# A change to a kernel

A Trainium2 kernel in Tile. Each change is traced through the code before it is run; then its result is given, and at the end why.

## The inputs

From the reference program:

~~~python
kernel_name = 'mk_conv_preact_d2_conv_nchw64_e1c7c7'
def setup_inputs(seed: int = 0):
    np.random.seed(seed)
    _w = jnp.asarray
    def _rec_inputs():
        import jax
        import jax.numpy as jnp
        _gk = jax.random.key(seed)
        x = -0.0006537 + 1.001 * jax.random.normal(jax.random.fold_in(_gk, 1), (4, 64, 96, 96), jnp.float32)
        return x
    x = _rec_inputs()
    def _L0_conv_setup():
        import jax, jax.numpy as jnp
        import numpy as np
        key = jax.random.key(seed)
        ks = jax.random.split(key, 10)
        B, C, H, W = (4, 64, 96, 96)
        C8 = C // 8
        R = C // 16
        s = 0.05
        return {'x': jax.random.normal(ks[0], (B, C, H, W), dtype=jnp.float32), 'wq': jax.random.normal(ks[1], (C8, C), dtype=jnp.float32) * s, 'bq': jnp.zeros((C8,), dtype=jnp.float32), 'wk': jax.random.normal(ks[2], (C8, C), dtype=jnp.float32) * s, 'bk': jnp.zeros((C8,), dtype=jnp.float32), 'wv': jax.random.normal(ks[3], (C, C), dtype=jnp.float32) * s, 'bv': jnp.zeros((C,), dtype=jnp.float32), 'ca_w1': jax.random.normal(ks[4], (R, C), dtype=jnp.float32) * s, 'ca_w2': jax.random.normal(ks[5], (C, R), dtype=jnp.float32) * s}
    _L0_conv_all = _L0_conv_setup()
    _L0_conv_in = {k: v for k, v in _L0_conv_all.items() if k in ('wq', 'bq', 'wk', 'bk', 'wv', 'bv', 'ca_w1', 'ca_w2', )}
    del _L0_conv_all
    def _L1_conv_setup():
        import jax, jax.numpy as jnp
        import numpy as np
        key = jax.random.key(seed)
        ks = jax.random.split(key, 5)
        B, C_in, C_out, H, W, k = (16, 64, 64, 256, 256, 16)
        scale = 1.0 / (C_in * C_out)
        return {'u': jax.random.normal(ks[0], (B, C_in, H, W), dtype=jnp.float32), 'W_pos_re': scale * jax.random.normal(ks[1], (C_in, C_out, k, k), dtype=jnp.float32), 'W_pos_im': scale * jax.random.normal(ks[2], (C_in, C_out, k, k), dtype=jnp.float32), 'W_neg_re': scale * jax.random.normal(ks[3], (C_in, C_out, k, k), dtype=jnp.float32), 'W_neg_im': scale * jax.random.normal(ks[4], (C_in, C_out, k, k), dtype=jnp.float32)}
    _L1_conv_all = _L1_conv_setup()
    _L1_conv_in = {k: v for k, v in _L1_conv_all.items() if k in ('W_pos_re', 'W_pos_im', 'W_neg_re', 'W_neg_im', )}
    del _L1_conv_all
    return {
        "x": x,
        "L0_conv_wq": _L0_conv_in["wq"],
        "L0_conv_bq": _L0_conv_in["bq"],
        "L0_conv_wk": _L0_conv_in["wk"],
        "L0_conv_bk": _L0_conv_in["bk"],
        "L0_conv_wv": _L0_conv_in["wv"],
        "L0_conv_bv": _L0_conv_in["bv"],
        "L0_conv_ca_w1": _L0_conv_in["ca_w1"],
        "L0_conv_ca_w2": _L0_conv_in["ca_w2"],
        "L1_conv_W_pos_re": _L1_conv_in["W_pos_re"],
        "L1_conv_W_pos_im": _L1_conv_in["W_pos_im"],
        "L1_conv_W_neg_re": _L1_conv_in["W_neg_re"],
        "L1_conv_W_neg_im": _L1_conv_in["W_neg_im"],
    }
~~~

## The kernel

This version passes the check below. Parts that the changes do not touch are left out, as marked.

~~~python
from contextlib import ExitStack
import concourse.bass as bass
import concourse.tile as tile
from concourse import mybir
from concourse._compat import with_exitstack
F32 = mybir.dt.float32
F32R = mybir.dt.float32r
AF = mybir.ActivationFunctionType
ALU = mybir.AluOpType
AX = mybir.AxisListType
PSUM = bass.MemoryType.PSUM
P = 128
B, C, H, W = 4, 64, 96, 96
N = H * W
NPAIR = B // 2
C8 = C // 8
R = C // 16
KW = 16
KH = 32
NB = 512
NBLK = N // NB
NCH = N // P
TILES = 2 * NCH
SIZE, HEAD = 7, 3
DIRECT = 7
AHEAD = 6 * SIZE
ALL = NPAIR * NBLK * TILES
ENGINES = {mybir.EngineType.PE, mybir.EngineType.Activation, mybir.EngineType.DVE}
LAG = 8
SIDE = 4
U = KH * KW * 4
UPAD = 4 * SIDE
STRIP = 8 * W
SQ = 32
NSQ = H // SQ
NSTRIP = N // STRIP
ADDED = (6, 8, 10)
GN_EPS = 1e-5
QK = 4 * C8
FIRST = {"wq": P, "wk": P, "wv": P + QK, "pav": P, "bq": 1, "bk": 1, "low": 2, "nhalf": 1,
         "bv": P, "bqk": QK}
SECOND = {"w1": 2 * R, "w2": P, "ident": P, "fw": 2 * KW, "fh": 4 * KH, "gh": 2 * H, "gw": 4 * W}
PLACE, _at = {}, 0
for _name, _n in {**FIRST, **SECOND}.items():
    PLACE[_name] = slice(_at, _at + _n)
    _at += _n
NCONST = _at
NFIRST = sum(FIRST.values())
NSLOT = 6
NLATE = 3 * NSQ * P
@with_exitstack
def tile_kernel(ctx: ExitStack, tc: tile.TileContext, x, cst, late, spec, out):
# ... lines 53 to 55 left out
    const = ctx.enter_context(tc.tile_pool(name="const", bufs=1))
    xpool = ctx.enter_context(tc.tile_pool(name="xpool", bufs=1))
    small = ctx.enter_context(tc.tile_pool(name="small", bufs=2))
    dram = ctx.enter_context(tc.tile_pool(name="dram", bufs=1, space=bass.MemoryType.DRAM))
    cs = const.tile([P, NCONST], F32, tag="cs", name="cs")
    xs = []
    for p in range(NPAIR):
        xt = xpool.tile([P, N], F32, tag=f"x{p}", name=f"x{p}")
        for s in range(9):
            cols = bass.ts(s, N // 9)
            queue = nc.scalar if p == 0 and s % 2 else nc.sync
            queue.dma_start(xt[:, cols], xf[bass.ts(p, P), cols])
        if p == 0:
# ... lines 69 to 71 left out
    vT = xpool.tile([P, NCH, P], F32, tag="vT", name="vT")
    def named(name, rows=P):
        return cs[:rows, PLACE[name]]
    pav, nhalf, low_sb, ident = named("pav"), named("nhalf"), named("low"), named("ident")
    turn = [0]
    def evacuate(dst, src):
        turn[0] ^= 1
        if turn[0]:
            nc.vector.tensor_copy(dst, src)
        else:
            nc.scalar.copy(dst, src)
    def group_stats(stats, bank, name):
        mv = small.tile([P, 2], F32, tag=f"mv_{name}", name=f"mv_{name}", bufs=1)
        mr = small.tile([P, 2], F32, tag=f"mr_{name}", name=f"mr_{name}")
        t = small.tile([P, 1], F32, tag="t", name=f"t_{name}")
        def first():
            nc.vector.bn_aggr(mv, stats.rearrange("p s k -> p (s k)"))
        def second():
            pm = bank(f"pm_{name}")
            nc.tensor.matmul(pm[:, 0:1], pav, mv[:, 0:1], start=True, stop=True)
            nc.vector.tensor_copy(mr[:, 0:1], pm[:, 0:1])
            d = small.tile([P, 1], F32, tag="d", name=f"d_{name}")
            nc.vector.tensor_tensor(d, mv[:, 0:1], mr[:, 0:1], ALU.subtract)
            nc.vector.scalar_tensor_tensor(t, d, d, mv[:, 1:2], ALU.mult, ALU.add)
        def third():
            pv = bank(f"pv_{name}")
            last = nc.tensor.matmul(pv[:, 0:1], pav, t, start=True, stop=True)
            ve = small.tile([P, 1], F32, tag="ve", name=f"ve_{name}")
            nc.vector.tensor_scalar(ve, pv[:, 0:1], GN_EPS, None, ALU.add)
            nc.gpsimd.tensor_tensor(mr[:, 1:2], ve, nhalf, ALU.pow)
            return last
        return mr, [first, second, third], mv
    def normalize(dst, src, mr):
        nc.vector.tensor_scalar(dst, src, mr[:, 0:1], mr[:, 1:2], ALU.subtract, ALU.mult)
    class Layer1:
        def __init__(self, p, gate, bank, move, queues):
            self.p, self.gate, self.bank, self.move, self.queues = p, gate, bank, move, queues
            self.vd = dram.tile([KH, 32, KW * C], F32, tag=f"vd{p}", name=f"vd_{p}")
            self.vt = None
        def combine(self, s, old):
            cols = bass.ts(s, STRIP)
            nc.vector.scalar_tensor_tensor(xs[self.p][:, cols], xs[self.p][:, cols], self.gate,
                                           old, ALU.mult, ALU.add)
        def spread(self, mr):
            p = self.p
            self.rs = small.tile([P, 3, 2], F32, tag="rs", name=f"rs_{p}")
# ... lines 118 to 124 left out
            m = small.tile([P, 2], F32, tag="m", name=f"m_{p}")
# ... lines 126 to 129 left out
        def constant_mode(self):
            for part in range(2):
                rows = bass.ts(part, C)
                at = self.ut[rows, 2 * part:2 * part + 2]
                nc.vector.tensor_tensor(at, at, self.rs[rows, 2, :], ALU.add)
# ... lines 135 to 176 left out
    class Hidden(Layer1):
        def __init__(self, p, gate, bank, move, work):
            super().__init__(p, gate, bank, move, (nc.sync,) * 3)
            self.work = work
            self.stats = small.tile([P, 2 * NSTRIP, 6], F32, tag="stats1", name=f"stats1_{p}")
            self.olds, self.xts, self.ah = {}, {}, None
            self.xd = dram.tile([NSTRIP, P, STRIP], F32, tag=f"xd{p}", name=f"xd_{p}")
            self.ad = dram.tile([H, 2 * KW, P], F32, tag=f"ad{p}", name=f"ad_{p}")
            self.zd = dram.tile([H, 2 * KW, 2, C], F32, tag=f"zd{p}", name=f"zd_{p}")
        def more_room(self):
            room = self.work.tile([P, 2 * KW * P], F32, tag="ah", name=f"room_{self.p}")
            rooms = [room[:, bass.ts(i, KW * C)] for i in range(4)]
            self.wts = (self.wts + rooms[:3]) * (KH // 8)
            self.place_of_vt = lambda: rooms[3]
        def fetch(self, s):
            p = self.p
            self.olds[s] = self.work.tile([P, STRIP], F32, tag="old", bufs=2, name=f"old_{p}_{s}")
            nc.sync.dma_start(self.olds[s], xf[bass.ts(p, P), bass.ts(s, STRIP)])
        def result(self, s, x1d):
            cols, old = bass.ts(s, STRIP), self.olds[s]
            if s + 1 < NSTRIP:
                self.fetch(s + 1)
            self.combine(s, old)
            nc.sync.dma_start(x1d[:, cols], xs[self.p][:, cols])
            nc.vector.transpose(old, xs[self.p][:, cols])
            nc.sync.dma_start(self.xd[s], old)
            for i in (2 * s, 2 * s + 1):
                nc.vector.bn_stats(self.stats[:, i, :], xs[self.p][:, bass.ts(i, STRIP // 2)])
        def turned(self, s):
            self.xts[s] = self.work.tile([W, STRIP // W * P], F32, tag="xT", bufs=2,
                                         name=f"xT_{self.p}_{s}")
            for n in range(NSQ):
                nc.sync.dma_start(
                    self.xts[s][bass.ts(n, SQ), :].rearrange("w (h k c) -> w h k c", k=4, c=SQ),
                    self.xd[s].rearrange("(k w) (h n c) -> n w h k c", k=4, n=NSQ, c=SQ)[n])
        def stats_steps(self):
            mr, steps, _ = group_stats(self.stats, self.bank, f"l1_{self.p}")
            return steps + [lambda: self.spread(mr)]
        def along_w(self, m):
# ... lines 216 to 220 left out
            ae = self.work.tile([P, NB], F32, tag="ae", bufs=2, name=f"ae_{self.p}_{m}")
            self.move(ae, pa)
            if self.ah is None:
                self.ah = self.work.tile([P, 2 * KW * P], F32, tag="ah", name=f"ah_{self.p}")
# ... lines 225 to 231 left out
        def along_h(self, b):
# ... lines 233 to 245 left out
            t = self.work.tile([P, NB], F32, tag="ae", bufs=2, name=f"t_{self.p}_{b}")
# ... lines 247 to 254 left out
        def weights(self, rows):
            for h in rows:
                nc.sync.dma_start(self.wts[h], spec[h])
        def back_h(self, e, half, b):
            first = e * KW + half * (KW // 2)
            ks, rows = slice(first, first + KW // 2), bass.ts(b, 2 * KH)
            pz = self.bank(f"pz_{self.p}_{b}_{e}_{half}")
            nc.tensor.matmul(pz[:H, :], named("gh")[rows, bass.ts(e, H)],
                             self.vt[rows, bass.ts(half, KW // 2 * C)], start=True, stop=True)
            zt = self.work.tile([P, NB], F32, tag="ae", bufs=2, name=f"zt_{self.p}_{b}_{first}")
            self.move(zt[:H, :], pz[:H, :])
            nc.sync.dma_start(self.zd[:, ks, b, :],
                                     zt[:H, :].rearrange("h (k o) -> h k o", o=C))
            if b == 1:
                for j in range(4):
                    nc.sync.dma_start(
                        self.z[32 * j + first:32 * j + first + KW // 2, :, :],
                        self.zd[j::4, ks, :, :].rearrange("h k b o -> k h (b o)"))
        def back_w(self, i, x1d):
            s = i // 2
            cols = bass.ts(s, STRIP)
            if i % 2 == 0:
                self.old = self.work.tile([P, STRIP], F32, tag="old", bufs=2,
                                          name=f"x1_{self.p}_{s}")
                nc.sync.dma_start(self.old, x1d[:, cols])
            py = self.bank(f"py_{self.p}_{i}")
            for b in range(2):
                nc.tensor.matmul(py[bass.ts(b, C), :4 * W], self.z[:, i, bass.ts(b, C)],
                                 named("gw"), start=True, stop=True)
            o = self.old[:, bass.ts(i % 2, 4 * W)]
            nc.vector.tensor_tensor(o, py[:, :4 * W], o, ALU.add)
            if i % 2:
                nc.sync.dma_start(outf[bass.ts(self.p, P), cols], self.old)
    with tc.tile_pool(name="work", bufs=1) as work, \
            tc.tile_pool(name="kv", bufs=1) as kvp, \
            tc.tile_pool(name="q", bufs=2) as qp, \
            tc.tile_pool(name="att", bufs=1) as attp, \
            tc.tile_pool(name="ps_s", bufs=1, space=PSUM) as ps_s:
        banks = ps_s.tile([P, 8, NB], F32, tag="banks", name="banks")
        spare = [0]
        at = attp.tile([P, 14, NB], F32, tag="at", name="at")
        kT = kvp.tile([P, NBLK, NB // 2], F32R, tag="kT", name="kT")
        split = [dram.tile([NBLK, QK, 3, NB], F32, tag=f"qk{p}", name=f"qk_{p}") for p in range(NPAIR)]
        def bank_a(name):
            return banks[:, spare[0], :]
        def halves(src, bias, name):
            shape = [P, src.shape[-1]]
            u = qp.tile(shape, F32, tag="turned", name=f"full_{name}")
            h = qp.tile(shape, F32R, tag="t", name=f"high_{name}", bufs=1)
            nc.vector.tensor_scalar(u, src, bias, None, ALU.add)
            nc.vector.tensor_copy(h, u)
            return u, h
        projected = [None]
        attended = [None]
        mark = [None]
        def low_or_high(dst, u, h, is_low):
            mark[0] = nc.vector.scalar_tensor_tensor(dst, h.bitcast(F32), is_low, u,
                                                     ALU.mult, ALU.add)
        def later(step):
            with tc.issue_after(mark[0].ins):
                step()
        def keys(p, s):
            pp = bank_a(f"pk_{p}_{s}")
            for e in range(2):
                cols = bass.ts(e, P // 2)
                projected[0] = nc.tensor.matmul(
                    pp[cols, :NB // 2], named("wk")[:, cols],
                    xs[p][:, bass.ts(2 * s + e, NB // 2)], start=True, stop=True)
            ku, kh = halves(pp[:, :NB // 2], named("bk"), f"k_{p}_{s}")
            low_or_high(kT[:, s, :], ku, kh, low_sb[:, 1:2])
        def values_of(p, s, width=P + QK):
            pp = banks[:, spare[0]:spare[0] + 2, :2 * width].rearrange(
                "p h (a m) -> p h a m", a=2)
            src = xs[p][:, bass.ts(s, NB)].rearrange("p (a m h) -> p a h m", a=2, h=2)
            for h in range(2):
                for a in range(2):
                    for e in range(2):
                        projected[0] = nc.tensor.matmul(
                            pp[bass.ts(e, P // 2), h, a, :], src[:, a, h, bass.ts(e, P // 2)],
                            named("wv")[:, :width], start=True, stop=True)
            def values():
                nc.vector.tensor_tensor(
                    vT[:, 4 * s:4 * s + 4, :].rearrange("p (h a) m -> p h a m", h=2),
                    pp[:, :, :, :P],
                    named("bv").unsqueeze(1).unsqueeze(1).to_broadcast([P, 2, 2, P]), ALU.add)
            if width == P:
                return values()
            u = qp.tile([P, 2, 2, QK], F32, tag="u", name=f"u_{p}_{s}", bufs=1)
            t = qp.tile([P, 3, 2, 2, QK], F32R, tag="t", name=f"t_{p}_{s}", bufs=1)
            nc.vector.tensor_tensor(
                u, pp[:, :, :, P:].rearrange("p h a m -> p a h m"),
                named("bqk").unsqueeze(1).unsqueeze(1).to_broadcast([P, 2, 2, QK]), ALU.add)
            values()
            of = u.rearrange("p a h (b t o) -> p t b (a h) o", b=2, t=2)
            pieces = [(of[:, 1, b].unsqueeze(3).to_broadcast([P, 4, C8, 2]),
                       t[:, b].rearrange("p a h (l o y) -> p l (a h) o y", l=2, y=2))
                      for b in range(2)]
            pieces += [(of[:, 0].rearrange("p b k o -> p k b o"),
                        t[:, 2].rearrange("p a h (b o l) -> p l (a h) b o", b=2, l=2))]
            for whole, to in pieces:
                nc.vector.tensor_copy(to[:, 0], whole)
                nc.vector.tensor_tensor(to[:, 1], whole, to[:, 0].bitcast(F32), ALU.subtract)
            turned = qp.tile([P, 3, 2, NB // 8], F32, tag="turned", name=f"turned_{p}_{s}")
            nc.vector.transpose(turned.rearrange("p k a (m h) -> p (k a) h m", h=2),
                                t.rearrange("p k a h m -> p (k a) h m").bitcast(F32))
            for g in range(4):
                nc.sync.dma_start(
                    split[p][s].rearrange("r k (a g m) -> g r (k a) m", a=2, g=4)[g],
                    turned[bass.ts(g, QK)].rearrange("r k a m -> r (k a) m"))
        def known_keys(p, s):
            for r in range(4):
                nc.sync.dma_start(
                    kT[bass.ts(r, QK), s, :].bitcast(F32),
                    split[p][s][:, r % 2, bass.ts(r // 2, NB // 2)])
        def queries(p, n):
            q = qp.tile([P, NB], F32R, tag="q", name=f"q_{p}_{n}")
            for i in range(8):
                nc.sync.dma_start(
                    q[bass.ts(i, QK // 2), :].bitcast(F32),
                    split[p][n][bass.ts(i // 2 % 2, QK // 2), 2, :])
            return q
        def first_queries():
            pq = bank_a("pq_first")
            projected[0] = nc.tensor.matmul(pq, named("wq"), xs[0][:, :NB], start=True, stop=True)
            qu, qh = at[:, 12, :], at[:, 13, :].bitcast(F32R)
            nc.vector.tensor_scalar(qu, pq, named("bq"), None, ALU.add)
            nc.vector.tensor_copy(qh, qu)
            q = qp.tile([P, NB], F32R, tag="q", name="q_first")
            low_or_high(q, qu, qh, low_sb[:, 0:1])
            return q
        def energies(t):
            for i in range(total[t] - sizes[t], total[t]):
                r = 32 * (i % 4)
                nc.tensor.matmul(banks[:, bank_of(i), :],
                                 kT[r:r + 32, i % TILES // 8, :].rearrange(
                                     "r (m h) -> r h m", h=2)[:, i // 4 % 2],
                                 ask[i // TILES][r:r + 32, :], start=True, stop=True)
        def bank_of(i):
            return order[burst[i]][i - total[burst[i]] + sizes[burst[i]]]
        def parts(t):
            head = heads[t]
            for lo, part in ((0, order[t][:head]), (head, order[t][head:])):
                if part:
                    yield 7 * (t % 2) + lo, min(part), len(part)
        def place(i):
            of, bank, _ = next(p for p in parts(burst[i]) if p[1] <= bank_of(i) < p[1] + p[2])
            return of + bank_of(i) - bank
        def sigmoids(t):
            for of, bank, n in parts(t):
                nc.scalar.activation(at[:, of:of + n, :], banks[:, bank:bank + n, :], AF.Sigmoid)
        def values_times(t):
            h = done[t - 1] if t else 0
            while h < done[t]:
                n = 1 if h % 2 or h + 1 == done[t] else 2
                yield h // 2, slice(h % 2 * NB // 2, (h % 2 + n) * NB // 2)
                h += n
        def attend(items):
            for pair, cols in items:
                n, j = divmod(pair, NCH)
                acc = banks[:, 7 - n % 2 * 7, :]
                for b in range(2):
                    half = slice(b * C, (b + 1) * C)
                    attended[0] = nc.tensor.matmul(
                        acc[half, cols], vT[:, j, half], at[:, place(2 * pair + b), cols],
                        start=(j == 0), stop=(j == NCH - 1 and cols.stop == NB))
                if j == NCH - 1 and cols.stop == NB:
                    p, m = divmod(n, NBLK)
                    blk = xs[p][:, bass.ts(m, NB)]
                    nc.vector.scalar_tensor_tensor(blk, acc, 1.0, blk, ALU.mult, ALU.add,
                                                   accum_out=sums[p][:, m:m + 1])
                    mark[0] = nc.vector.tensor_reduce(maxs[p][:, m:m + 1], blk, AX.X, ALU.max)
        def stats_of(p):
            stats = small.tile([P, NBLK, 6], F32, tag="stats", name=f"stats0_{p}")
            mr, steps, mv = group_stats(stats, bank_a, f"l0_{p}")
            each = [lambda s=s: nc.vector.bn_stats(stats[:, s, :], xs[p][:, bass.ts(s, NB)])
                    for s in range(NBLK)]
            norm = [lambda s=s: normalize(xs[p][:, bass.ts(s, NB)], xs[p][:, bass.ts(s, NB)], mr)
                    for s in range(NBLK)]
            return each + steps, norm, mv
        sums = [small.tile([P, NBLK], F32, tag=f"sums{p}", name=f"sums_{p}") for p in range(2)]
        maxs = [small.tile([P, NBLK], F32, tag=f"maxs{p}", name=f"maxs_{p}") for p in range(2)]
        def after(p):
            f = small.tile([P, 2], F32, tag="f", name=f"f_{p}")
            hid = small.tile([2 * R, 2], F32, tag="hid", name=f"hid_{p}")
            gate = small.tile([P, 1], F32, tag="gate", name=f"gate_{p}")
            def means():
                tot = small.tile([P, 1], F32, tag="tot", name=f"tot_{p}")
                nc.vector.tensor_reduce(tot, sums[p], AX.X, ALU.add)
                nc.vector.tensor_scalar(f[:, 0:1], tot, 1.0 / N, None, ALU.mult)
                nc.vector.tensor_reduce(f[:, 1:2], maxs[p], AX.X, ALU.max)
            def hidden():
                ph = bank_a(f"ph_{p}")
                nc.tensor.matmul(ph[:2 * R, 0:2], named("w1"), f, start=True, stop=True)
                nc.vector.tensor_scalar(hid, ph[:2 * R, 0:2], 0.0, None, ALU.max)
            def gates():
                pg = bank_a(f"pg_{p}")
                projected[0] = nc.tensor.matmul(pg[:, 0:2], named("w2", 2 * R), hid,
                                                start=True, stop=True)
                gsum = small.tile([P, 1], F32, tag="gsum", name=f"gsum_{p}")
                nc.vector.tensor_reduce(gsum, pg[:, 0:2], AX.X, ALU.add)
                nc.scalar.activation(gate, gsum, AF.Sigmoid)
            return gate, [means, hidden, gates], f
        def warm(s, n=NB):
            return nc.tensor.matmul(banks[:, 7, :n], xs[0][:, s * NB:s * NB + P], xs[0][:, s * NB:s * NB + n],
                                    start=True, stop=True)
        each, norm0, _ = stats_of(0)
        for s, step in enumerate(each):
            last = step()
            if s < NBLK:
                warm(s, NB // 2)
        with tc.issue_after(last.ins):
            warm(NBLK - 3)
        def warm_behind():
            with tc.issue_after(projected[0].ins):
                warm(NBLK - 1, NB // 2)
        norm0[0]()
        norm0[1]()
        spare[0] = 2
        keys(0, 0)
        warm_behind()
        spare[0] = 3
        q = first_queries()
        warm_behind()
        spare[0] = 0
        values_of(0, 0, P)
        warm_behind()
        together, alone, ends = {}, {}, {}
        def end(t, step):
            ends.setdefault(t, []).append(step)
        chain, ready, started = [], [0], [0]
        def follow(own, step, wait=1, since=0):
            chain.append((own, step, wait, since))
        early = []
        def fetch():
            held = xpool.tile([P, N], F32, tag="x0", name="w_early")
            early.extend(held[:, bass.ts(i, KW * C)] for i in range(9))
            for i, w in enumerate(early):
                nc.gpsimd.dma_start(w, spec[NSLOT + i])
        def second_layer(first):
            gate, steps, _ = after(0)
            end(first + 1, steps[0])
            for step in steps[1:]:
                follow(True, step, 2)
            l1 = Hidden(0, gate, bank_a, lambda dst, src: nc.vector.tensor_copy(dst, src), work)
            x1d = dram.tile([P, N], F32, tag="x1", name="x1d")
            end(first + 3, lambda: l1.fetch(0))
            for s in range(NSTRIP):
                end(first + 7 + 6 * s, lambda s=s: l1.result(s, x1d))
                end(first + 9 + 6 * s, lambda s=s: l1.turned(s))
            for m in range(H // 16):
                follow(True, lambda m=m: l1.along_w(m), 1, 22 + 12 * m)
            stats = l1.stats_steps()
            follow(None, stats[0])
            for step in stats[1:]:
                follow(True, step, 2)
            def workspace():
                ws = xpool.tile([P, N], F32, tag="x0", name="ws")
                l1.ut = ws[:, :U + UPAD]
                rows = [ws[:, U + UPAD + KW * C * i:U + UPAD + KW * C * (i + 1)]
                        for i in range(6)]
                l1.wts = rows[:5]
                l1.vms = [rows[5]] * (KH // 4)
                l1.z = ws[:, U + UPAD:U + UPAD + 3072].rearrange("q (h m) -> q h m", m=P)
                l1.weights(range(5))
            def more_room():
                l1.more_room()
                l1.weights(range(5, 8))
                l1.constant_mode()
            def mixing(q, half):
                l1.mix(q, half)
                if half and q + 2 < KH // 4:
                    l1.weights(range(4 * q + 8, 4 * q + 12))
            follow(None, workspace)
            for b in range(2):
                follow(True, lambda b=b: l1.along_h(b), 2)
            follow(None, more_room)
            for q in range(KH // 4):
                for half in range(2):
                    follow(True, lambda q=q, half=half: mixing(q, half), 2)
            for i in range(8):
                follow(True, lambda i=i: l1.back_h(i // 4, i // 2 % 2, i % 2), 2 if i else 7)
            for i in range(H // 4):
                follow(False, lambda i=i: l1.back_w(i, x1d), 2 if i else 9)
            follow(None, fetch, 30)
        each, norm1, mv1 = stats_of(1)
        again = vT.rearrange("p j m -> p (j m)")
        kept = [TILES * (NPAIR * NBLK - 1) + 2 * (STRIP // P) * (s + 1) for s in range(NSTRIP)]
        ask, asked, known, valued, normal, renewed, again_at = {0: q}, 1, 2, 2, 3, 0, 0
        heads = [HEAD]
        sizes, total, order, done, block, edges = [5], [5], [list(range(2, 7))], [], [], set()
        way = 1
        together[-1] = [None]
        while len(done) < len(sizes):
            t, was = len(done), done[-1] if done else 0
            n = max(1, -(-was // TILES))
            edge = TILES * n
            crossing = edge < min(ALL, total[t] - 1)
            block.append(n if crossing else n - 1)
            if crossing:
                edges.add(t)
                for i in range(4):
                    if n >= 10 and 4 * (n - 10) + i < NBLK:
                        end(t + 2 + i, norm1[4 * (n - 10) + i])
                    if 4 * (n - 1) + i <= NBLK:
                        end(t + 2 + i, each[4 * (n - 1) + i])
                if n in (6, 7):
                    alone[t + 3] = each[NBLK + n - 5]
                if n == NBLK:
                    second_layer(t)
                    ready[0] = started[0] = t
            elif total[t] < ALL:
                steps = together.setdefault(t, [])
                if known < DIRECT and known <= (total[t] + 2 * SIZE - 1) // 8:
                    steps.append((1, lambda s=known: keys(0, s)))
                    known += 1
                while (valued < min(NBLK, (total[t] + 4 * SIZE - 1) // 8 + 1)
                       and sum(n for n, _ in steps) <= 2):
                    steps.append((2, lambda s=valued: values_of(0, s)))
                    if valued >= DIRECT:
                        end(t, lambda s=valued: known_keys(0, s))
                    valued += 1
                while normal < min(NBLK, valued + 2):
                    end(t, norm0[normal])
                    normal += 1
                if renewed < NBLK and was >= TILES * (NBLK - 1) + 8 * (renewed + 1):
                    steps.append((2, lambda s=renewed: values_of(1, s)))
                    end(t, lambda s=renewed: known_keys(1, s))
                    renewed += 1
                if asked < NPAIR * NBLK and total[t] + AHEAD >= TILES * asked:
                    end(t, lambda n=asked: ask.update({n: queries(n // NBLK, n % NBLK)}))
                    asked += 1
                while chain and not steps and t not in alone:
                    own, step, wait, since = chain[0]
                    if t < max(ready[0] + wait, started[0] + since):
                        break
                    if own:
                        alone[t] = step
                    elif own is None:
                        end(t, step)
                    else:
                        steps.append((1, step))
                    ready[0] = t
                    chain.pop(0)
            if total[t] == ALL:
                done.append(ALL)
                break
            few = crossing or t in alone
            free = range(1, 7) if few else range(7) if block[t] % 2 == 0 else range(1, 8)
            if crossing:
                way = 1 if n % 2 else -1
            elif together.get(t - 1):
                way = -way
            heads.append(max(HEAD, sum(size for size, _ in together.get(t, ()))))
            order.append(list(free)[::way][:ALL - total[t]])
            sizes.append(len(order[-1]))
            total.append(total[t] + sizes[-1])
            to = was + sizes[-1]
            if to > total[t] - to % 2:
                to = max(total[-1] - LAG, min(to, total[t] - total[t] % 2))
            done.append(max(edge + 2, to) if crossing else min(edge, to))
            while again_at < NSTRIP and done[t] >= kept[again_at]:
                end(t, lambda s=again_at: nc.sync.dma_start(
                    again[:, bass.ts(s, STRIP)], xf[bass.ts(1, P), bass.ts(s, STRIP)]))
                again_at += 1
        T = len(sizes)
        for s in range(again_at, NSTRIP):
            end(T - 1, lambda s=s: nc.sync.dma_start(
                again[:, bass.ts(s, STRIP)], xf[bass.ts(1, P), bass.ts(s, STRIP)]))
        burst = [t for t, size in enumerate(sizes) for _ in range(size)]
        assert not chain and renewed == NBLK and asked == NPAIR * NBLK
        energies(0)
        sigmoids(0)
        later(norm0[2])
        spare[0] = 7
        keys(0, 1)
        spare[0] = 0
        values_of(0, 1)
        with tc.manual_schedule(engines=ENGINES):
            put_off = []
            for t in range(T):
                if t + 1 < T:
                    energies(t + 1)
                if t in alone:
                    spare[0] = block[t] % 2 * 7
                    alone[t]()
                items = list(values_times(t))
                old = sum(1 for pair, _ in items if t and 2 * pair < total[t - 1])
                attend(items[:old])
                if t + 1 < T:
                    sigmoids(t + 1)
                at_work = next((i for i in range(old, len(items)) if sum(
                    c.stop - c.start for _, c in items[:i]) >= (heads[min(t + 1, T - 1)] + 1) * NB // 2), len(items))
                attend(items[old:at_work])
                i = 0
                for size, step in together.get(t, ()):
                    spare[0] = min(order[t + 1][i:i + size])
                    i += size
                    step()
                attend(items[at_work:])
                put_off += ends.get(t, [])
                if t + 1 not in edges:
                    for step in put_off:
                        step()
                    put_off = []
        spare[0] = 7
        gate, steps, f = after(1)
        with tc.issue_after(attended[0].ins):
            for n in (NB, NB // 2):
                nc.tensor.matmul(banks[:, 3, :n], cs[:, :P], cs[:, :n], start=True, stop=True)
        for step in steps:
            step()
    with tc.tile_pool(name="tail", bufs=1, reuse_waits="tile") as tail, \
            ExitStack() as banks:
        def psum(name, bufs=1):
            return banks.enter_context(
                tc.tile_pool(name=name, bufs=bufs, space=PSUM, reuse_waits="tile"))
        def place_of(tag, name):
            return tail.tile([P, KW * C], F32, tag=tag, name=name)
        def weight(tag, h):
            wts[h] = place_of(tag, f"w_{h}")
            nc.gpsimd.dma_start(wts[h], spec[h])
        wts = {NSLOT + i: w for i, w in enumerate(early)}
        for h in range(NSLOT - 4):
            weight(f"w{h}", h)
        lc = tail.tile([P, NLATE], F32, tag="late", name="lc")
        nc.gpsimd.dma_start(lc, late)
        fw = lc[:, :NSQ * P]
        fh = lc[:, NSQ * P:3 * NSQ * P].rearrange("q (s m) -> q s m", s=2)
        w_mid = tail.tile([P, 4 * KW * C], F32, tag="z", name="w_mid")
        for i in range(4):
            wts[NSLOT - 4 + i] = w_mid[:, bass.ts(i, KW * C)]
            nc.gpsimd.dma_start(wts[NSLOT - 4 + i], spec[NSLOT - 4 + i])
        def occupy(n, behind, pool):
            pd = pool.tile([P, NB], F32, tag="idle", name=f"idle_{behind.ins.name}")
            with tc.issue_after(behind.ins):
                for _ in range(n):
                    nc.tensor.matmul(pd, cs[:, :P], cs[:, :NB], start=True, stop=True)
        small_bank = psum("ps_m")
        l1 = Layer1(1, gate, lambda name: small_bank.tile([P, NB], F32, tag="m", name=name),
# ... lines 694 to 699 left out
        less = small.tile([P, 1], F32, tag="less", name="less")
        nc.vector.tensor_scalar(less, mv[:, 0:1], -1.0, None, ALU.mult)
        squares = small.tile([P, NSTRIP], F32, tag="squares", name="squares")
        pa_bank, pu_bank = psum("ps_w"), psum("ps_u")
        pu = [pu_bank.tile([P, NB], F32, tag=f"u{b}", name=f"pu_{b}") for b in range(2)]
# ... lines 705 to 709 left out
        for s in range(NSTRIP):
# ... lines 711 to 718 left out
            if i == 0:
                pa = pa_bank.tile([P, 2 * NB], F32, tag="a", name=f"pa_{n}", bufs=2)
# ... lines 721 to 740 left out
        var = small.tile([P, 1], F32, tag="var", name="var")
# ... lines 742 to 756 left out
        l1.ut = tail.tile([P, U + UPAD], F32, tag="u", name="u_1")
# ... lines 758 to 773 left out
        l1.vms = [tail.tile([P, KW * C], F32, tag="vm", bufs=4, name=f"vm_{q}")
# ... lines 775 to 777 left out
        l1.bank = lambda name: mix_bank.tile([P, NB], F32, tag="v", name=name, bufs=7)
# ... lines 779 to 785 left out
        pz = [[pz_bank.tile([P, NB], F32, tag=f"z{b}{i}", name=f"pz_{b}_{i}") for i in range(4)]
# ... lines 787 to 795 left out
        z = tail.tile([P, P, SQ], F32, tag="z", name="z_1")
# ... lines 797 to 803 left out
        HG = 4
        rows_of = x1.rearrange("q (j g m) -> q g j m", j=NSQ, m=HG * W)
        for g in range(SQ // HG):
            py = py_bank.tile([P, NSQ, NB], F32, tag="y", name=f"py_{g}")
# ... lines 808 to 817 left out
def _constants(l0):
    import numpy as np
    kh = np.r_[0:KH // 2, H - KH // 2:H]
# ... lines 821 to 828 left out
    def put(name, what, rows=slice(0, P)):
        a[rows, PLACE[name]] = what
    for name, w, bias in (("wq", "wq", "bq"), ("wk", "wk", "bk")):
# ... lines 832 to 846 left out
    put("bv", np.tile(l0["bv"], 2)[None, :])
# ... lines 848 to 854 left out
    put("gh", np.tile(np.concatenate(gh, 1), (2, 1)))
# ... lines 856 to 858 left out
    for c, s in ((ch, sh), (sh, -ch)):
        for n in range(NSQ):
            rows = slice(n * SQ, (n + 1) * SQ)
            m = np.concatenate([np.kron(np.eye(2), c[rows]), np.kron(np.eye(2), s[rows])], 1)
            b.append(np.tile(m, (2, 1)))
    return a, np.concatenate(b, 1).astype(np.float32)
def kernel(**inputs):
# ... lines 866 to 881 left out
    for name, a in sent.items():
        arrays[f"in_{name}_dram"] = np.ascontiguousarray(a)
        args.append(nc.dram_tensor(f"in_{name}_dram", a.shape, mybir.dt.from_np(a.dtype),
                                   kind="ExternalInput").ap())
    args.append(nc.dram_tensor("out_0_dram", (B, C, H, W), F32, kind="ExternalOutput").ap())
# ... lines 887 to 891 left out
~~~

## The check

Each version is built for the chip and then run in the instruction-level simulator with its race detector on. The run must end, and the outputs must be finite and agree with the reference within bounds. A version can fail by a data race, a semaphore race, a deadlock, NaN or inf, wrong values, a read of memory that it has not written, or a refusal by the build. The simulator fills memory that was never written with NaN and refuses most reads of bytes that still belong to an earlier tile. Tile gives a tile its slot at its first write; tiles of one tag take their slots in the order in which the code first writes them, while other ready work may be reordered; a deadlock over slots is found when the kernel is built. The race detector takes semaphore waits and drains, with what follows from them, as order. Queue order serves between TensorE's matmuls and transposes, except in the row-tile case below; on another engine it does not order a compute instruction's write after an earlier compute instruction's read, whatever the distance. It also counts as data races, when nothing orders them, two engines on one PSUM bank and 32-partition quadrant, reads included; two matmuls from different row tiles of one tiling mode into one bank and quadrant; and two Pool instructions in which different Q7 cores both read or both write the same 16 partitions, the cores being counted from each operand's start partition. A wait on an engine's compute instruction covers its earlier compute instructions. Most reads of SBUF or PSUM bytes last written under another tensor's name are refused, padding included.

## Change 1, to the kernel above

~~~diff
--- before.py
+++ after.py
@@ -21,7 +21,7 @@
 NBLK = N // NB
 NCH = N // P
 TILES = 2 * NCH
-SIZE, HEAD = 7, 3
+SIZE, HEAD = 7, 4
 DIRECT = 7
 AHEAD = 6 * SIZE
 ALL = NPAIR * NBLK * TILES
@@ -293,17 +293,10 @@
         banks = ps_s.tile([P, 8, NB], F32, tag="banks", name="banks")
         spare = [0]
         at = attp.tile([P, 14, NB], F32, tag="at", name="at")
-        kT = kvp.tile([P, NBLK, NB // 2], F32R, tag="kT", name="kT")
+        kT = kvp.tile([P, NBLK, 2, P], F32R, tag="kT", name="kT")
         split = [dram.tile([NBLK, QK, 3, NB], F32, tag=f"qk{p}", name=f"qk_{p}") for p in range(NPAIR)]
         def bank_a(name):
             return banks[:, spare[0], :]
-        def halves(src, bias, name):
-            shape = [P, src.shape[-1]]
-            u = qp.tile(shape, F32, tag="turned", name=f"full_{name}")
-            h = qp.tile(shape, F32R, tag="t", name=f"high_{name}", bufs=1)
-            nc.vector.tensor_scalar(u, src, bias, None, ALU.add)
-            nc.vector.tensor_copy(h, u)
-            return u, h
         projected = [None]
         attended = [None]
         mark = [None]
@@ -320,8 +313,16 @@
                 projected[0] = nc.tensor.matmul(
                     pp[cols, :NB // 2], named("wk")[:, cols],
                     xs[p][:, bass.ts(2 * s + e, NB // 2)], start=True, stop=True)
-            ku, kh = halves(pp[:, :NB // 2], named("bk"), f"k_{p}_{s}")
-            low_or_high(kT[:, s, :], ku, kh, low_sb[:, 1:2])
+            shape = [P, NB // 2]
+            u = qp.tile(shape, F32, tag="turned", name=f"full_k_{p}_{s}")
+            nc.vector.tensor_scalar(u.rearrange("p (h m) -> p m h", h=2),
+                                    pp[:, :NB // 2].rearrange("p (m h) -> p m h", h=2),
+                                    named("bk"), None, ALU.add)
+            def rest():
+                h = qp.tile(shape, F32R, tag="t", name=f"high_k_{p}_{s}", bufs=1)
+                nc.vector.tensor_copy(h, u)
+                low_or_high(kT[:, s, :, :].rearrange("p h m -> p (h m)"), u, h, low_sb[:, 1:2])
+            return rest
         def values_of(p, s, width=P + QK):
             pp = banks[:, spare[0]:spare[0] + 2, :2 * width].rearrange(
                 "p h (a m) -> p h a m", a=2)
@@ -338,34 +339,39 @@
                     pp[:, :, :, :P],
                     named("bv").unsqueeze(1).unsqueeze(1).to_broadcast([P, 2, 2, P]), ALU.add)
             if width == P:
-                return values()
+                values()
+                return None
             u = qp.tile([P, 2, 2, QK], F32, tag="u", name=f"u_{p}_{s}", bufs=1)
-            t = qp.tile([P, 3, 2, 2, QK], F32R, tag="t", name=f"t_{p}_{s}", bufs=1)
             nc.vector.tensor_tensor(
                 u, pp[:, :, :, P:].rearrange("p h a m -> p a h m"),
                 named("bqk").unsqueeze(1).unsqueeze(1).to_broadcast([P, 2, 2, QK]), ALU.add)
             values()
-            of = u.rearrange("p a h (b t o) -> p t b (a h) o", b=2, t=2)
-            pieces = [(of[:, 1, b].unsqueeze(3).to_broadcast([P, 4, C8, 2]),
-                       t[:, b].rearrange("p a h (l o y) -> p l (a h) o y", l=2, y=2))
-                      for b in range(2)]
-            pieces += [(of[:, 0].rearrange("p b k o -> p k b o"),
-                        t[:, 2].rearrange("p a h (b o l) -> p l (a h) b o", b=2, l=2))]
-            for whole, to in pieces:
-                nc.vector.tensor_copy(to[:, 0], whole)
-                nc.vector.tensor_tensor(to[:, 1], whole, to[:, 0].bitcast(F32), ALU.subtract)
-            turned = qp.tile([P, 3, 2, NB // 8], F32, tag="turned", name=f"turned_{p}_{s}")
-            nc.vector.transpose(turned.rearrange("p k a (m h) -> p (k a) h m", h=2),
-                                t.rearrange("p k a h m -> p (k a) h m").bitcast(F32))
-            for g in range(4):
-                nc.sync.dma_start(
-                    split[p][s].rearrange("r k (a g m) -> g r (k a) m", a=2, g=4)[g],
-                    turned[bass.ts(g, QK)].rearrange("r k a m -> r (k a) m"))
+            def rest():
+                t = qp.tile([P, 3, 2, 2, QK], F32R, tag="t", name=f"t_{p}_{s}", bufs=1)
+                of = u.rearrange("p a h (b t o) -> p t b (a h) o", b=2, t=2)
+                pieces = [(of[:, 1, b].unsqueeze(3).to_broadcast([P, 4, C8, 2]),
+                           t[:, b].rearrange("p a h (l o y) -> p l (a h) o y", l=2, y=2))
+                          for b in range(2)]
+                pieces += [(of[:, 0].rearrange("p b k o -> p k b o"),
+                            t[:, 2].rearrange("p a h (b o l) -> p l (a h) b o", b=2, l=2))]
+                for whole, to in pieces:
+                    nc.vector.tensor_copy(to[:, 0], whole)
+                    nc.vector.tensor_tensor(to[:, 1], whole, to[:, 0].bitcast(F32), ALU.subtract)
+                turned = qp.tile([P, 3, 2, NB // 8], F32, tag="turned", name=f"turned_{p}_{s}")
+                nc.vector.transpose(turned.rearrange("p k a (m h) -> p (k a) h m", h=2),
+                                    t.rearrange("p k a h m -> p (k a) h m").bitcast(F32))
+                for g in range(4):
+                    nc.sync.dma_start(
+                        split[p][s].rearrange("r k (a g m) -> g r (k a) m", a=2, g=4)[g],
+                        turned[bass.ts(g, QK)].rearrange("r k a m -> r (k a) m"))
+            return rest
         def known_keys(p, s):
+            come = work.tile([P, STRIP], F32, tag="old", bufs=2, name=f"come_{p}_{s}")[:, :NB // 2]
             for r in range(4):
-                nc.sync.dma_start(
-                    kT[bass.ts(r, QK), s, :].bitcast(F32),
-                    split[p][s][:, r % 2, bass.ts(r // 2, NB // 2)])
+                nc.gpsimd.dma_start(come[bass.ts(r, QK), :],
+                                    split[p][s][:, r % 2, bass.ts(r // 2, NB // 2)])
+            return lambda: nc.vector.tensor_copy(
+                kT[:, s, :, :], come.rearrange("p (m h) -> p h m", h=2))
         def queries(p, n):
             q = qp.tile([P, NB], F32R, tag="q", name=f"q_{p}_{n}")
             for i in range(8):
@@ -386,8 +392,7 @@
             for i in range(total[t] - sizes[t], total[t]):
                 r = 32 * (i % 4)
                 nc.tensor.matmul(banks[:, bank_of(i), :],
-                                 kT[r:r + 32, i % TILES // 8, :].rearrange(
-                                     "r (m h) -> r h m", h=2)[:, i // 4 % 2],
+                                 kT[r:r + 32, i % TILES // 8, i // 4 % 2, :],
                                  ask[i // TILES][r:r + 32, :], start=True, stop=True)
         def bank_of(i):
             return order[burst[i]][i - total[burst[i]] + sizes[burst[i]]]
@@ -470,7 +475,7 @@
         norm0[0]()
         norm0[1]()
         spare[0] = 2
-        keys(0, 0)
+        keys(0, 0)()
         warm_behind()
         spare[0] = 3
         q = first_queries()
@@ -481,6 +486,10 @@
         together, alone, ends = {}, {}, {}
         def end(t, step):
             ends.setdefault(t, []).append(step)
+        def arrive(t, p, s):
+            come = []
+            end(t, lambda: come.append(known_keys(p, s)))
+            end(t + 3, lambda: come[0]())
         chain, ready, started = [], [0], [0]
         def follow(own, step, wait=1, since=0):
             chain.append((own, step, wait, since))
@@ -541,9 +550,20 @@
         kept = [TILES * (NPAIR * NBLK - 1) + 2 * (STRIP // P) * (s + 1) for s in range(NSTRIP)]
         ask, asked, known, valued, normal, renewed, again_at = {0: q}, 1, 2, 2, 3, 0, 0
         heads = [HEAD]
-        sizes, total, order, done, block, edges = [5], [5], [list(range(2, 7))], [], [], set()
+        sizes, total, order, done, block, edges = [5], [5], [[4, 5, 6, 3, 2]], [], [], set()
         way = 1
-        together[-1] = [None]
+        def bank_order(few, odd, n):
+            if way < 0:
+                odd = not odd
+            if few:
+                a = [4, 5, 6, 3, 2, 1]
+            elif not odd:
+                a = [4, 5, 6, 3, 2, 1, 0]
+            elif 0 < n < HEAD:
+                a = [5, 6, 7, 4, 3, 2, 1]
+            else:
+                a = [4, 5, 6, 7, 3, 2, 1]
+            return a if way > 0 else [7 - bank for bank in a]
         while len(done) < len(sizes):
             t, was = len(done), done[-1] if done else 0
             n = max(1, -(-was // TILES))
@@ -571,14 +591,14 @@
                        and sum(n for n, _ in steps) <= 2):
                     steps.append((2, lambda s=valued: values_of(0, s)))
                     if valued >= DIRECT:
-                        end(t, lambda s=valued: known_keys(0, s))
+                        arrive(t, 0, valued)
                     valued += 1
                 while normal < min(NBLK, valued + 2):
                     end(t, norm0[normal])
                     normal += 1
                 if renewed < NBLK and was >= TILES * (NBLK - 1) + 8 * (renewed + 1):
                     steps.append((2, lambda s=renewed: values_of(1, s)))
-                    end(t, lambda s=renewed: known_keys(1, s))
+                    arrive(t, 1, renewed)
                     renewed += 1
                 if asked < NPAIR * NBLK and total[t] + AHEAD >= TILES * asked:
                     end(t, lambda n=asked: ask.update({n: queries(n // NBLK, n % NBLK)}))
@@ -599,13 +619,11 @@
                 done.append(ALL)
                 break
             few = crossing or t in alone
-            free = range(1, 7) if few else range(7) if block[t] % 2 == 0 else range(1, 8)
-            if crossing:
-                way = 1 if n % 2 else -1
-            elif together.get(t - 1):
+            if together.get(t - 1):
                 way = -way
-            heads.append(max(HEAD, sum(size for size, _ in together.get(t, ()))))
-            order.append(list(free)[::way][:ALL - total[t]])
+            beside = sum(size for size, _ in together.get(t, ()))
+            heads.append(HEAD - 1 if 0 < beside < HEAD else HEAD)
+            order.append(bank_order(few, block[t] % 2, beside)[:ALL - total[t]])
             sizes.append(len(order[-1]))
             total.append(total[t] + sizes[-1])
             to = was + sizes[-1]
@@ -626,9 +644,9 @@
         sigmoids(0)
         later(norm0[2])
         spare[0] = 7
-        keys(0, 1)
+        keys(0, 1)()
         spare[0] = 0
-        values_of(0, 1)
+        values_of(0, 1)()
         with tc.manual_schedule(engines=ENGINES):
             put_off = []
             for t in range(T):
@@ -645,12 +663,16 @@
                 at_work = next((i for i in range(old, len(items)) if sum(
                     c.stop - c.start for _, c in items[:i]) >= (heads[min(t + 1, T - 1)] + 1) * NB // 2), len(items))
                 attend(items[old:at_work])
-                i = 0
+                i, put_by = 0, []
                 for size, step in together.get(t, ()):
+                    if len(put_by) > 1:
+                        put_by.pop(0)()
                     spare[0] = min(order[t + 1][i:i + size])
                     i += size
+                    put_by += [step() or (lambda: None)]
+                attend(items[at_work:])
+                for step in put_by:
                     step()
-                attend(items[at_work:])
                 put_off += ends.get(t, [])
                 if t + 1 not in edges:
                     for step in put_off:
~~~

### Trace

1. The diff, hunk by hunk.
 - `HEAD` goes from 3 to 4.
 - `kT` becomes `[P, NBLK, 2, P]`, same bytes; `halves` goes.
 - `keys` writes `u` (tag "turned", 2 slots) in h-major order and returns `rest`, which writes tag "t" and `kT`.
 - `values_of` writes `u` (tag "u", `bufs=1`) and `vT`; the pieces, the transpose and the DMAs move into a returned `rest` (tags "t", "turned", DRAM `split`).
 - `known_keys` loads into a "old" tile by `nc.gpsimd`, and returns a copy into `kT`.
 - `energies` reads `kT[..., i // 4 % 2, :]`.
 - `arrive` splits `known_keys` over bursts t and t+3.
 - `bank_order` and new `heads` replace the PSUM bank order.
 - The prologue calls the returned `rest` at once; the burst loop puts them off in `put_by`.

2. kT layout. Before, column 2m+h of the row held key (m,h), and `energies` picked h with a stride. Now `u.rearrange("p (h m) -> p m h", h=2)` receives `pp` viewed as `p m h`, so u[h*128+m] = pp[2m+h]. The flattened store lands at `kT[s, h, m]`, and `energies` reads the same h. `known_keys` copies `come` as `p (m h) -> p h m`. Both writers and the reader agree, 128 columns each.

3. Removal of `halves`: its printed caller was `keys` only; `first_queries` uses `at[:, 12]` and `at[:, 13]`. No caller is left dangling.

4. Do the head groups stay contiguous for `sigmoids`, which reads `min(part)` and `len(part)`? With head 4: [4,5,6,3] is 3-6 and [2,1,0] is 0-2; [4,5,6,7] and [3,2,1] too. With head 3: [4,5,6] and [3,2,1,0]; [5,6,7] and [4,3,2,1]. Mirrors by 7 - bank keep this. The `few` list has [4,5,6,3] and [2,1]. The first burst [4,5,6,3,2] with head 4 gives 3-6 and 2. Contiguity holds.

5. Plan by hand. TILES = 144, SIZE = 7. The first total is 5.
 - t=0: total 5. known 2 <= (5+13)//8 = 2, so `keys(0,2)`, sum 1. valued 2 < (5+27)//8+1 = 5, so `values_of(0,2)`, sum 3; loop ends. Not crossing, 7 banks, total 12.
 - t=1: total 12. known 3 <= 25//8 = 3: keys 3; values 3. Total 19.
 - t=2: total 19. known 4 <= 32//8 = 4: keys 4; values 4. Total 26.
 - t=3: total 26. known 5 <= 39//8 = 4 is false, so no keys. valued 5 < 53//8+1 = 7: `values_of(0,5)`, sum 2. The loop condition `<= 2` still holds and 6 < 7: `values_of(0,6)`, sum 4.
 So burst 3 has two `values_of` steps side by side.

6. Banks for that burst: `way` is -1, +1, -1, +1 for t=0..3, block 0, beside 4, so order [4,5,6,3,2,1,0], head 4. The first step has `spare[0]` = min(4,5) = 4, banks 4-5. The second has min(6,3) = 3, banks 3-4. Is bank 4 a conflict? The second step's matmuls write bank 4 after `values()` and the `u` add of the first have been issued on VectorE; both touch the tile `banks`, so Tile draws the write-after-read wait. Values are kept, at the price of a wait.

7. Does `put_by` hold more than the tags allow? In burst 3 the loop reads:
 `if len(put_by) > 1: put_by.pop(0)()`, then `put_by += [step() or (lambda: None)]`.
 First trip: put_by is empty; `values_of(0,5)` runs, writes `u_0_5` and leaves its `rest` in put_by (length 1). Second trip: length 1 is not > 1, so nothing is popped; `values_of(0,6)` runs and issues
 `u = qp.tile([P, 2, 2, QK], F32, tag="u", ..., bufs=1)` with its `nc.vector.tensor_tensor(u, pp..., ALU.add)`.
 Only after `attend(items[at_work:])` does `for step in put_by: step()` issue the first `rest`, whose `nc.vector.tensor_copy(to[:, 0], whole)` and subtract read `u_0_5`.

8. Can the slot of "u" be free at that point? There is one slot. A tile is released once all its accessors are done, and the accessors of `u_0_5` include the copies of its `rest`, issued on VectorE after the write of `u_0_6`. The write of `u_0_6` needs that slot. So on VectorE the order is: write u_0_6, then the reads of u_0_5; and the former waits for the latter.

9. Could the scheduler move the reads ahead? The burst loop stands under `tc.manual_schedule(engines=ENGINES)`, and ENGINES holds `EngineType.DVE` with PE and Activation, so the code's order is taken as kept on VectorE. Both instructions are `nc.vector`, not `nc.any`. Nothing releases the reads earlier. The wait closes on itself.

10. Did the old code have this? There the pieces followed `values()` inside the same call, so all readers of `u` were issued before the next `values_of`. The split into `rest` without a second slot for "u" makes the cycle. A burst with keys and values together (such as t=0..2) is harmless, since the keys' `u` is in "turned" with two slots and there is one "u".

11. Remaining places. For keys then values, the keys' `rest` takes "t" and is issued before the values' `rest`, in code order, so the single "t" slot frees in time. `come` uses "old", 2 slots, written by a DMA from `nc.gpsimd`, which is not in ENGINES; a third `come` waits at the DMA for a VectorE copy issued at t+3, while VectorE goes on. The hidden layer's `fetch` starts much later. The F32 to F32R copy into `kT` is an ordinary VectorE cast. None of these comes before burst 3.

12. Weighing. Steps 5 to 9 give a cycle fixed by the plan's arithmetic and independent of timing: the single "u" slot is asked for by `u_0_6` while the readers of `u_0_5` stand behind it on the same ordered engine. The bank overlap of step 6 is ordered by dependencies. The forecast is a deadlock over slots, found when the kernel is built.

Verdict before the run: it deadlocks (chance of passing: 7 in 100).

### Result

The version deadlocked.

~~~text
DeadlockException: Deadlock detected!
Tile ws_9626 (needed by I-9627, InstDMACopy from kernel.py::257) is waiting for a slot of tag 'x0' of pool 'xpool' (bufs=1); all of that tag's slots are held by x0_67.
Tile u_0_6_426 (needed by I-427, InstTensorTensor from kernel.py::345) is waiting for a slot of tag 'u' of pool 'q' (bufs=1); all of that tag's slots are held by u_0_5_415.
Tile q_0_2_1368 (needed by I-1369, InstDMACopy from kernel.py::378) is waiting for a slot of tag 'q' of pool 'q' (bufs=2); all of that tag's slots are held by q_0_1_966, q_first_178.
If the tiles on a line above must be live at the same time, raise bufs= for their tag or give some of them another tag.
  line 909, in kernel: with tile.TileContext(nc) as tc:
~~~

## Trying a fix

Trace steps 7 to 9 hold: `u_0_6_426`, needed by I-427 at line 345, wants the one slot of tag "u", held by `u_0_5_415`, whose readers follow in `put_by`. The `ws` and `q_0_2` lines are work stuck behind it. Two such tiles need room; tag "turned" has two slots and needs no extra space.

The deferral in `arrive` is also too late. `total[t]` is 5 + 7t, so `values_of(0,7)` falls in t=4 and its copy at the end of t=7. But `energies(8)`, issued at the start of t=7, covers 54 to 60, and 56 onward read `kT[:, 7]`. The same gap of three bursts holds for blocks 7 to 17. The copy must be issued by the end of t+2.

~~~diff
--- before.py
+++ after.py
@@ -342,5 +342,5 @@
                 values()
                 return None
-            u = qp.tile([P, 2, 2, QK], F32, tag="u", name=f"u_{p}_{s}", bufs=1)
+            u = qp.tile([P, 2, 2, QK], F32, tag="turned", name=f"u_{p}_{s}")
             nc.vector.tensor_tensor(
                 u, pp[:, :, :, P:].rearrange("p h a m -> p a h m"),
@@ -490,5 +490,5 @@
             come = []
             end(t, lambda: come.append(known_keys(p, s)))
-            end(t + 3, lambda: come[0]())
+            end(t + 2, lambda: come[0]())
         chain, ready, started = [], [0], [0]
         def follow(own, step, wait=1, since=0):
~~~

In burst 3 the tiles `u_0_5` and `u_0_6` take both "turned" slots; each `rest` reads its `u` before it first writes its `turned`, so a slot is free by then. Beside keys the same order works. Copies at t+2 precede `energies`, and at most about two `come` tiles are live. Space falls by 512 bytes per partition. The remaining risk is a fault that the deadlock hid, in the new bank order or left-out lines. Chance of passing: 80 in 100.

The patched version passed the check.

The run confirms that with both edits the slot cycle is gone; the patched version was not run on a chip. The patch cures the fault. Both deferred `rest` calls stay, but `u` shares the "turned" slots, so a later write there may wait for the `split` stores, and the copy into `kT` is put off by two bursts instead of three. No run tested the `t + 2` edit alone; it rests on the plan's arithmetic.

## Why change 1 failed

A slot frees when all its tile's accessors are done, so on an engine kept in code order a write into a single-slot tag must not stand before that engine's reads of the tile it replaces. The rule comes from `bufs=1` and the message. Before the change the pieces were issued inside `values_of`, ahead of the next call.

The second rule is read from the code, and no run shows it alone: Tile orders accesses as the code issues them, so a copy issued after its reader gives that reader nothing.

On a chip. The build stops while the instructions are being ordered, so no program exists and nothing reaches a chip.

The trace in hindsight. Steps 7 and 8 decided it, on the plan in step 5; the message names the tiles of blocks 5 and 6 that the plan puts side by side. Step 9 took the VectorE order from the name `manual_schedule`; the result agrees with it. The trace did not compare the copy at t+3 with the `energies` that reads it.

Two steps are false, 11 and 6. Step 11: "The hidden layer's `fetch` starts much later." For pair 1, the last `known_keys` needs `was >= 2592`, which the plan acts on no earlier than one burst after the crossing at 2592, while `l1.fetch(0)` is set at `first + 3`; they are at most about two bursts apart on tag "old". The message shows no stall there, and the patched version passed. The last sentence of step 11 is false too: keys stand before values in bursts 0 to 2, as step 5 finds.

Step 6 has the wrong banks. The diff removes `together[-1] = [None]`, so `way` is +1, -1, +1, -1 for t=0..3, and t=3 plans the order [3,2,1,0,4,5,6]. The two `values_of` steps take banks 2-3 and 0-1, so the overlap on bank 4, which step 12 repeats, does not exist; the verdict did not rest on it.

To carry over. When a change defers a function's reads of a tile to a later callback, run the schedule for one call more than the tile's tag has slots: on an engine kept in code order, the write that needs a slot must not precede that engine's deferred reads that free it. Where a write is deferred, check also that it is still issued before its first reader.
